# A change to a kernel

A Trainium2 kernel in raw Bass. Each change is traced through the code before it is run; then its result is given, and at the end why.

## The inputs

From the reference program:

~~~python
kernel_name = 'mk_adj_resnorm_d4_adj_512_94b99a'
~~~

The reference program's inputs, by name, type and shape:

~~~text
x: float32 [3327, 512]
adj: int32 [3327, 3327]
L0_gnn_W_self: float32 [512, 512]
L0_gnn_b_self: float32 [512]
L0_gnn_W_nb: float32 [512, 512]
L0_gnn_b_nb: float32 [512]
L0_gnn_W_comb: float32 [1024, 512]
L0_gnn_b_comb: float32 [512]
L1_gnn_W1: float32 [512, 512]
L1_gnn_b1: float32 [512]
L1_gnn_a1: float32 [512]
L1_gnn_a2: float32 [512]
L1_gnn_b2: float32 []
L2_gnn_W: float32 [8, 512, 64]
L2_gnn_a1: float32 [8, 64]
L2_gnn_a2: float32 [8, 64]
L3_gnn_W: float32 [8, 512, 64]
L3_gnn_a: float32 [8, 128]
~~~

## The kernel

This version passes the check below. Parts that the changes do not touch are left out, as marked.

~~~python
from contextlib import ExitStack
import concourse.bass as bass
from concourse import mybir
ALU = mybir.AluOpType
ACT = mybir.ActivationFunctionType
AX = mybir.AxisListType.X
F32 = mybir.dt.float32
BF16 = mybir.dt.bfloat16
F32R = mybir.dt.float32r
I32 = mybir.dt.int32
U8 = mybir.dt.uint8
RMAX = bass.bass_isa.ReduceOp.max
P = 128
BANK = 512
N = 3327
T = -(-N // P)
NP = T * P
LAST = N - (T - 1) * P
D = 512
C = D // P
# ... lines 21 to 25 left out
class Chain:
    def __init__(self, eng, sem):
        self.eng, self.sem, self.base, self.n = eng, sem, 0, 0
    def at(self, base):
        self.base, self.n = base, 0
    def link(self, ins):
        ins.then_inc(self.sem, 1)
        self.n += 1
        self.eng.wait_ge(self.sem, self.base + self.n)
def each_tile(eng, step):
    with eng.Fori(0, T // 2 - 1) as pair:
        for p in range(2):
            step(pair * 2 + p, p, 2)
    for p in range(2):
        step(T - 2 + p, p, 1 - p)
def row_tile(dram, t):
    return dram.rearrange("(t p) d -> t p d", p=P)[t]
def gnn_kernel(nc, x, adj, L0_gnn_W_self, L0_gnn_b_self, L0_gnn_W_nb, L0_gnn_b_nb, L0_gnn_W_comb, L0_gnn_b_comb,
               L1_gnn_W1, L1_gnn_b1, L1_gnn_a1, L1_gnn_a2, L1_gnn_b2, L2_gnn_W, L2_gnn_a1, L2_gnn_a2,
# ... lines 45 to 61 stand in the diff
                 a2=L1_gnn_a2.rearrange("(h o) -> h o", h=1), b1=L1_gnn_b1, b2=L1_gnn_b2, elu=True),
            dict(H=8, W=head(L2_gnn_W), a1=L2_gnn_a1, a2=L2_gnn_a2, b1=None, b2=None, elu=True),
            dict(H=8, W=head(L3_gnn_W), a1=L3_gnn_a[:, 0:64], a2=L3_gnn_a[:, 64:128], b1=None, b2=None, elu=False),
        ]
        for n, layer in enumerate(layers, 1):
            with ExitStack() as whole:
                m.attention_state(nc, whole, f"L{n}", layer["H"])
                with ExitStack() as s:
                    project(nc, s, m, f"L{n}", layer)
                m.end_stage()
                with ExitStack() as s:
                    if layer["H"] == 1:
                        attend_one_head(nc, s, m, f"L{n}")
                    else:
                        attend_heads(nc, s, m, f"L{n}", layer["H"])
                m.end_stage()
                if layer["H"] > 1:
                    with ExitStack() as s:
                        finish_heads(nc, s, m, f"L{n}", layer["H"], layer["elu"], out if n == len(layers) else None)
                    m.end_stage()
class Memory:
# ... lines 83 to 89 stand in the diff
        self.stats = sb("stats", [P, T, 6], F32)
        self.y = dram("y_scratch", [NP, D])
        self.x = dram("x_scratch", [NP, D])
        self.self_part = dram("self_scratch", [NP, D])
        self.h = dram("h_scratch", [NP, D])
        self.rows = dram("r_scratch", [8, NP])
        self.num = dram("num_scratch", [T, 8, 64, P])
        self.den = dram("den_scratch", [T, 8, P])
        self.nc, self.stage_sems = nc, []
    def sem(self, name):
        self.stage_sems.append(self.nc.alloc_semaphore(name=name))
        return self.stage_sems[-1]
    def end_stage(self):
        self.nc.clear_and_free_semaphores(self.stage_sems)
        self.stage_sems = []
        self.nc.all_engine_barrier()
    def attention_state(self, nc, ctx, name, H):
        sb = lambda n, s, d: ctx.enter_context(nc.sbuf_tensor(f"{name}_{n}", s, d))
        self.u = sb("u", [P, H, T], F32)
        self.b = sb("b", [P, H, T], F32)
# ... lines 110 to 116 stand in the diff
        ps = lambda n, s: s2.enter_context(nc.psum_tensor(n, s, F32))
        space = m.zs[:].rearrange("p t s d -> p (t s d)").bitcast(F32)
        size = 2 * C * D
        w_in, wT, wc = (space[:, n * size:(n + 1) * size].rearrange("p (w c n) -> p w c n", w=2, c=C) for n in range(3))
        bias_col = sb("bias_col", [P, 2, C])
        bias_wide = sb("bias_wide", [P, 2, C, P])
        bias_comb = sb("bias_comb", [P, D])
        ones = sb("ones_row", [P, P])
# ... lines 125 to 133 stand in the diff
                sp.dma_start(w_in[:, 0], w_self.rearrange("(c p) n -> p c n", p=P)).then_inc(loaded, 16)
                sp.dma_start(w_in[:, 1], w_nb.rearrange("(c p) n -> p c n", p=P)).then_inc(loaded, 16)
                sp.dma_start(wc[:, 0], w_comb[0:D].rearrange("(c p) n -> p c n", p=P)).then_inc(loaded, 16)
                sp.dma_start(wc[:, 1], w_comb[D:2 * D].rearrange("(c p) n -> p c n", p=P)).then_inc(loaded, 16)
                with nc.allow_non_contiguous_dma("two small bias columns"):
                    sp.dma_start(bias_col[:, 0], b_self.rearrange("(c p) -> p c", p=P)).then_inc(loaded, 16)
                    sp.dma_start(bias_col[:, 1], b_nb.rearrange("(c p) -> p c", p=P)).then_inc(loaded, 16)
                sp.dma_start(bias_comb[:], b_comb.partition_broadcast(P)).then_inc(loaded, 16)
                sp.wait_ge(loaded, 7 * 16)
            @block.gpsimd
            def _(pool):
                nc.gpsimd.memset(m.ident[:], 0.0).then_inc(zeroed, 1)
                nc.gpsimd.memset(m.identb[:], 0.0).then_inc(zeroed, 1)
                pool.wait_ge(zeroed, 2)
                for t in (m.ident, m.identb):
                    nc.gpsimd.affine_select(out=t[:], in_=t[:], compare_op=ALU.not_equal, fill=1.0, base=0,
                                            pattern=[[-1, P]], channel_multiplier=1).then_inc(ident_ready, 1)
            @block.vector
            def _(dve):
                nc.vector.memset(ones[:], 1.0).then_inc(wide, 1)
                dve.wait_ge(wide, 1)
                dve.wait_ge(loaded, 7 * 16)
                for w in range(2):
                    for c in range(C):
# ... lines 158 to 165 stand in the diff
            def _(act):
# ... lines 167 to 172 stand in the diff
                pe.wait_ge(loaded, 7 * 16)
                for n in range(2 * C):
                    w, c = n // C, n % C
                    if n >= 2:
                        pe.wait_ge(copied, n - 1)
                    for k in range(C):
                        last = nc.tensor.transpose(pT[:, n % 2, k * P:(k + 1) * P],
                                                   w_in[:, w, k, c * P:(c + 1) * P], m.ident[:])
                    last.then_inc(transposed, 1)
                pe.wait_ge(copied, 2 * C)
                for n in range(2 * C):
                    w, k = n // C, n % C
                    if n >= 2:
                        pe.wait_ge(product_used, n - 1)
                    for c in range(C):
                        last = nc.tensor.matmul(pF[:, n % 2], wT[:, w, c, k * P:(k + 1) * P], wc[:, w, c],
                                                start=c == 0, stop=c == C - 1)
                    last.then_inc(product, 1)
                pe.wait_ge(wide, 2 * C + 1)
                for n in range(2 * C):
# ... lines 193 to 210 stand in the diff
        def _(sp):
            sp.wait_ge(cleared, 1)
            def load(t, p, left):
                sp.wait_ge(transposed, t + 1)
                if not left:
                    sp.dma_start(x_in[0:LAST, p], x[(T - 1) * P:N]).then_inc(x_here[p], 16)
                else:
                    full = x[0:(T - 1) * P].rearrange("(t p) d -> t p d", p=P)
                    sp.dma_start(x_in[:, p], full[t]).then_inc(x_here[p], 16)
            each_tile(sp, load)
        @block.gpsimd
        def _(pool):
            nc.gpsimd.memset(x_in[:], 0.0).then_inc(cleared, 1)
        @block.tensor
        def _(pe):
            def transposes(t, p):
                pe.wait_ge(x_here[p], (t - p) * 8 + 16)
                pe.wait_ge(xT_ready, t + 1)
                for c in range(C):
                    last = nc.tensor.transpose(pT[:, p, c * P:(c + 1) * P], x_in[:, p, c * P:(c + 1) * P], m.ident[:])
                last.then_inc(transposed, 1)
            def products(t, p, left):
                if left:
# ... lines 234 to 257 stand in the diff
                act.wait_ge(z_ready, t + 3)
                nc.scalar.activation(m.zs[:, t, 0], pZ[:, p], ACT.Copy).then_inc(z_top, 1)
                act.wait_ge(self_made, t + 3)
                act.dma_start(row_tile(m.self_part, t), self_out[:, p]).then_inc(stored[p], 16)
            copy_xT(0, 0)
            each_tile(act, step)
            for p in range(2):
                act.wait_ge(stored[p], 16 * (T // 2 + 1))
        @block.vector
        def _(dve):
            dve.sem_inc(self_made, 2)
            dve.sem_inc(pZ_read, 2)
# ... lines 270 to 276 stand in the diff
                nc.vector.tensor_tensor(self_out[:, p], pS[:, p], m.fold_bias[:], ALU.add).then_inc(self_made, 1)
                dve.wait_ge(z_top, t + 1)
                nc.vector.tensor_tensor(rest[:, p], pZ[:, p], m.zs[:, t, 0], ALU.subtract).then_inc(pZ_read, 1)
                dve.wait_ge(pZ_read, t + 3)
                own.link(nc.vector.tensor_copy(m.zs[:, t, 1], rest[:, p]))
                nc.vector.tensor_tensor(m.zs[:, t, 2], rest[:, p], m.zs[:, t, 1], ALU.subtract)
            each_tile(dve, step)
def aggregate(nc, ctx, m, x, adj):
    sb = lambda n, s, d=F32: ctx.enter_context(nc.sbuf_tensor(n, s, d))
    HALF = NP // 2
    GROUP = 8
    GROUPS = -(-T // GROUP)
    adj_in = sb("ag_adj", [P, 2, HALF], I32)
    masked = sb("ag_masked", [P, NP], BF16)
# ... lines 291 to 297 left out
    pT = ctx.enter_context(nc.psum_tensor("ag_pT", [P, GROUPS, GROUP, P], BF16))
    pA = ctx.enter_context(nc.psum_tensor("ag_pA", [P, 2, BANK], F32))
    adj_here = [m.sem(f"ag_adj_here{h}") for h in range(2)]
    cleared, adj_masked, transposed, maskT_ready, stored_mask, aggregated, pA_read, rows_here, rows_used, y_ready, \
        y_stored, chain = (m.sem("ag_" + n) for n in (
            "cleared", "adj_masked", "transposed", "maskT_ready", "stored_mask", "aggregated", "pA_read", "rows_here",
            "rows_used", "y_ready", "y_stored", "chain"))
    with nc.Block() as block:
        @block.sync
        def _(sp):
            sp.wait_ge(cleared, 2)
            def load(t, p, left):
                for h in range(2):
                    cols = HALF if h == 0 else N - HALF
                    sp.wait_ge(adj_masked, t * 2 + h + 1)
                    if not left:
                        sp.dma_start(adj_in[0:LAST, h, 0:cols], adj[(T - 1) * P:N, h * HALF:h * HALF + cols])\
                          .then_inc(adj_here[h], 16)
                    else:
                        full = adj[0:(T - 1) * P].rearrange("(t p) j -> t p j", p=P)
# ... lines 318 to 321 left out
        def _(pool):
            pool.memset(x_in[:], 0.0).then_inc(cleared, 1)
            def step(t, p, left):
                pool.wait_ge(maskT_ready, (t + 2) * GROUPS)
                nc.gpsimd.tensor_copy(m.mask[:, :, bass.ts(t, P)], maskT[:, p]).then_inc(stored_mask, 1)
# ... lines 327 to 329 left out
        def _(act):
            act.wait_ge(cleared, 2)
            def rows(t, left):
                act.wait_ge(rows_used, t + 1)
                if not left:
# ... lines 335 to 339 left out
            def copies(t, p):
                act.wait_ge(aggregated, t + 1)
                act.wait_ge(stored_mask, t + 1)
                for g in range(GROUPS):
                    k = min(GROUP, T - g * GROUP)
                    act.wait_ge(transposed, t * GROUPS + g + 1)
                    nc.scalar.activation(maskT[:, p, g * GROUP:g * GROUP + k], pT[:, g, 0:k],
                                         ACT.Copy).then_inc(maskT_ready, 1)
# ... lines 348 to 358 left out
        def _(pe):
            def transposes(t, p):
                for g in range(GROUPS):
# ... lines 362 to 365 left out
                    for c in range(k):
                        last = nc.tensor.transpose(pT[:, g, c], masked[:, bass.ts(g * GROUP + c, P)], m.identb[:])
                    last.then_inc(transposed, 1)
            def step(t, p, left):
# ... lines 370 to 373 left out
                for j in range(T):
                    for part in range(3):
                        last = nc.tensor.matmul(pA[:, p], maskT[:, p, j], m.zs[:, j, part],
                                                start=j == 0 and part == 0, stop=j == T - 1 and part == 2)
                last.then_inc(aggregated, 1)
# ... lines 379 to 382 left out
        def _(dve):
            own = Chain(dve, chain)
            nc.vector.memset(adj_in[:], 0).then_inc(cleared, 1)
# ... lines 386 to 389 left out
            def mask_rows(t):
                if not isinstance(t, int) or t > 0:
                    dve.wait_ge(transposed, t * GROUPS)
                for h in range(2):
                    dve.wait_ge(adj_here[h], (t + 1) * 16)
                    nc.vector.tensor_scalar(masked[:, h * HALF:(h + 1) * HALF], adj_in[:, h], 0.0, 0.0, ALU.is_gt,
                                            ALU.add, accum_out=degree[:, t, h:h + 1]).then_inc(adj_masked, 1)
            def step(t, p, left):
                if left >= 2:
                    mask_rows(t + 2)
                own.at(t * 5)
                dve.wait_ge(adj_masked, t * 2 + 4)
                own.link(nc.vector.tensor_tensor(small[:, 0:1], degree[:, t, 0:1], degree[:, t, 1:2], ALU.add))
                own.link(nc.vector.tensor_scalar(m.empty[:, bass.ts(t, 1)], small[:, 0:1], 0.0, None, ALU.is_equal))
# ... lines 404 to 407 left out
                nc.vector.scalar_tensor_tensor(out=part[:], in0=pA[:, p], scalar=small[:, 1:2], in1=self_in[:],
                                               op0=ALU.mult, op1=ALU.add).then_inc(pA_read, 1)
# ... lines 410 to 419 left out
def load_moments(nc, dve, own, m, mean, rstd, work, std_ready):
# ... lines 421 to 423 left out
    own.link(v.tensor_tensor(work[:], st[:, :, 1], st[:, :, 4], ALU.subtract))
    own.link(v.tensor_scalar(mean[:], mean[:], 0.5, None, ALU.mult))
    own.link(v.tensor_scalar(work[:], work[:], 0.5, None, ALU.mult))
    own.link(v.tensor_tensor(work[:], work[:], work[:], ALU.mult))
    own.link(v.tensor_tensor(rstd[:], st[:, :, 2], st[:, :, 5], ALU.add))
    own.link(v.tensor_scalar(rstd[:], rstd[:], 1.0 / D, EPS, ALU.mult, ALU.add))
    own.link(v.tensor_tensor(work[:], work[:], rstd[:], ALU.add))
    std_ready(work)
MOMENT_LINKS = 8
def project(nc, ctx, m, name, layer):
    H, b1, b2 = layer["H"], layer["b1"], layer["b2"]
    O = D // H
    PARTS = 2 if H > 1 else 1
    ROWS = H * T // PARTS
    sb = lambda n, s, d=F32: ctx.enter_context(nc.sbuf_tensor(f"{name}p_{n}", s, d))
    ps = lambda n, s: ctx.enter_context(nc.psum_tensor(f"{name}p_{n}", s, F32))
    W = sb("W", [P, C, D])
    a1, a2 = sb("a1", [P, H, O]), sb("a2", [P, H, O])
# ... lines 442 to 448 stand in the diff
    f1, f2, R = sb("f1", [P, H, T]), sb("f2", [P, H, T]), sb("R", [P, H, T])
    f2_top, f2_max = sb("f2_top", [P, H]), sb("f2_max", [P, H])
    mean, rstd, shift, work = (sb(n, [P, T]) for n in ("mean", "rstd", "shift", "work"))
    over_n = sb("over_n", [P, P])
    rT = sb("rT", [P, 2, P])
    pT, pH = ps("pT", [P, 2, BANK]), ps("pH", [P, 2, BANK])
    pR, pM = ps("pR", [P, 2, BANK]), ps("pM", [P, BANK])
# ... lines 456 to 473 stand in the diff
                sp.dma_start(b1_wide[:], b1.partition_broadcast(P)).then_inc(loaded, 16)
                sp.dma_start(b2_wide[:], b2.partition_broadcast(P)).then_inc(loaded, 16)
            def load(t, p, left):
                sp.wait_ge(x_ready, t + 1)
                sp.dma_start(y_in[:, p], row_tile(m.y, t)).then_inc(y_here[p], 16)
            each_tile(sp, load)
            for q in range(PARTS):
                sp.wait_ge(rows_out, q + 1)
                heads = m.rows[q * (H // PARTS):(q + 1) * (H // PARTS)]
                sp.dma_start(heads.rearrange("h (t p) -> (h t) p", p=P), rT[0:ROWS, q]).then_inc(rows_stored, 16)
            sp.wait_ge(rows_stored, 16 * PARTS)
        @block.gpsimd
        def _(pool):
            own = Chain(pool, summed)
            nc.gpsimd.memset(h_sum[:], 0.0).then_inc(sum_start, 1)
            pool.wait_ge(sum_start, 1)
            def step(t, p, left):
                pool.wait_ge(h_ready, t + 3)
                own.at(t + 2)
                rows = P if left else LAST
                own.link(nc.gpsimd.tensor_tensor(h_sum[0:rows], h_sum[0:rows], h_out[0:rows, p], ALU.add))
            each_tile(pool, step)
            pool.wait_ge(tops, 1)
            nc.gpsimd.partition_all_reduce(f2_max[:], f2_top[:], P, RMAX).then_inc(maxed, 1)
        @block.tensor
        def _(pe):
            def transposes(t, p):
                pe.wait_ge(x_ready, t + 3)
                pe.wait_ge(xT_ready, t + 1)
                for c in range(C):
                    last = nc.tensor.transpose(pT[:, p, c * P:(c + 1) * P], x_out[:, p, c * P:(c + 1) * P], m.ident[:])
                last.then_inc(transposed, 1)
# ... lines 506 to 519 stand in the diff
            pe.wait_ge(exps, 3)
            flat = R[:].rearrange("p h t -> p (h t)")
            for q in range(PARTS):
# ... lines 523 to 531 stand in the diff
                act.wait_ge(x_stored[p], (t - p) * 8 + 16)
                nc.scalar.activation(x_out[:, p], y_in[:, p], ACT.Identity, scale=rstd[:, bass.ts(t, 1)],
                                     bias=shift[:, bass.ts(t, 1)]).then_inc(x_ready, 1)
                act.wait_ge(x_ready, t + 3)
                act.dma_start(row_tile(m.x, t), x_out[:, p]).then_inc(x_stored[p], 16)
# ... lines 537 to 543 stand in the diff
                if b1 is None:
                    act.wait_ge(projected, t + 3)
                    act.wait_ge(f_done, t * 2 + 2)
                    act.wait_ge(summed, t + 1)
                    act.wait_ge(h_stored[p], (t - p) * 8 + 16)
                    nc.scalar.activation(h_out[:, p], pH[:, p], ACT.Copy).then_inc(h_ready, 1)
                if left >= 2:
                    copy_xT(t + 2, p)
                act.wait_ge(h_ready, t + 3)
                act.dma_start(row_tile(m.h, t), h_out[:, p]).then_inc(h_stored[p], 16)
            act.wait_ge(moments_ready, 1)
            for t in range(2):
                normalise(t, t)
            for t in range(2):
                copy_xT(t, t)
# ... lines 559 to 562 left out
            for n, t in enumerate((m.b, m.u, R)):
                act.wait_ge(args, n + 1)
                nc.scalar.activation(t[:, 0:H], t[:, 0:H], ACT.Exp).then_inc(exps, 1)
        @block.vector
        def _(dve):
            v = nc.vector
            own = Chain(dve, chain)
            own.link(v.memset(over_n[:], 1.0 / N))
            dve.sem_inc(x_ready, 2)
            dve.sem_inc(projected, 2)
            dve.sem_inc(transposed, 2)
            dve.sem_inc(h_ready, 2)
            dve.sem_inc(f_done, 4)
            dve.sem_inc(summed, 2)
            for p in range(2):
                dve.sem_inc(x_stored[p], 16)
                dve.sem_inc(h_stored[p], 16)
            def std(w):
                dve.sem_inc(var_ready, 1)
            load_moments(nc, dve, own, m, mean, rstd, work, std)
            dve.wait_ge(std_ready, 1)
# ... lines 584 to 608 stand in the diff
            wide = lambda a: a[:].rearrange("p (h o) -> p h o", o=1).broadcast_to([P, H, T])
            own.link(v.tensor_tensor(f2[:], f2[:], wide(f2_max), ALU.subtract))
            v.tensor_scalar(m.b[:, 0:H], f2[:], B_SHIFT, None, ALU.add).then_inc(args, 1)
            v.tensor_scalar(m.u[:, 0:H], f2[:], -(1 - SLOPE), -U_SHIFT, ALU.mult, ALU.add).then_inc(args, 1)
            own.link(v.tensor_tensor(f1[:], f1[:], wide(f2_max), ALU.add))
            if b2 is not None:
                own.link(v.tensor_scalar(f1[:], f1[:], b2_wide[:], None, ALU.add))
            own.link(v.tensor_scalar(f1[:], f1[:], 1 - SLOPE, -U_SHIFT, ALU.mult, ALU.add))
            v.tensor_scalar(R[:], f1[:], R_TOP, None, ALU.min).then_inc(args, 1)
            dve.wait_ge(meaned, 1)
            v.tensor_copy(m.mean_h[:], pM[:])
            for q in range(PARTS):
                dve.wait_ge(rowsT, q + 1)
                v.tensor_copy(rT[0:ROWS, q], pR[0:ROWS, q, 0:P]).then_inc(rows_out, 1)
class Finish:
    def __init__(self, nc, sb, m, name, elu):
# ... lines 625 to 630 left out
        self.x_here = [m.sem(f"{name}_x_here{p}") for p in range(2)]
        self.y_stored = [m.sem(f"{name}_y_stored{p}") for p in range(2)]
        self.shared, self.negated, self.exped, self.y_ready, self.acc_read, self.chain, self.chain2 = (
            m.sem(f"{name}_{n}") for n in ("shared", "negated", "exped", "y_ready", "acc_read", "chain", "chain2"))
    def start(self, dve):
# ... lines 636 to 638 left out
        self.own, self.own2 = Chain(dve, self.chain), Chain(dve, self.chain2)
# ... lines 640 to 655 left out
    def divide(self, dve, t, p, den, pieces):
        v, m, own, share = self.nc.vector, self.m, self.own, self.share[:, p]
        own.at(t * 2)
        heads = den.shape[1]
        own.link(v.tensor_scalar(self.rden[:, 0:heads], den, m.empty[:, bass.ts(t, 1)], None, ALU.add))
        own.link(v.reciprocal(self.rden[:, 0:heads], self.rden[:, 0:heads]))
        if heads == 1:
            for to, num in pieces:
                last = v.tensor_scalar(share[:, to], num, self.rden[:, 0:1], None, ALU.mult)
        else:
            r = self.rden[:, 0:heads].rearrange("p (h o) -> p h o", o=1).broadcast_to([P, heads, D // heads])
            last = v.tensor_tensor(share.rearrange("p (h o) -> p h o", h=heads),
                                   pieces.rearrange("p (h o) -> p h o", h=heads), r, ALU.mult)
        last.then_inc(self.acc_read, 1)
        dve.wait_ge(self.acc_read, t + 3)
        v.scalar_tensor_tensor(out=share, in0=m.mean_h[:], scalar=m.empty[:, bass.ts(t, 1)], in1=share,
                               op0=ALU.mult, op1=ALU.add).then_inc(self.shared, 1)
    def residual(self, dve, t, p):
        v, m, own, share, neg = self.nc.vector, self.m, self.own2, self.share[:, p], self.neg[:, p]
# ... lines 675 to 688 left out
def attend_one_head(nc, ctx, m, name):
    sb = lambda n, s, d=F32: ctx.enter_context(nc.sbuf_tensor(f"{name}a_{n}", s, d))
    W = 2 * P
    CH = T // 2
    HALF = D // 2
    R = sb("R", [P, 2, W])
# ... lines 695 to 697 left out
    w_high = sb("w_high", [P, 2, W], F32R)
    w_low = sb("w_low", [P, 2, W], F32R)
# ... lines 700 to 702 left out
    acc = ctx.enter_context(nc.psum_tensor(f"{name}a_acc", [P, 2, 2, 2, BANK], F32))
    v_here, r_here, x_here, y_stored = ([m.sem(f"{name}a_{n}{p}") for p in range(2)] for n in (
        "v_here", "r_here", "x_here", "y_stored"))
    b_cut, v_cut, v_ready, w_ready, high_ready, low_ready, w_used, dens, scaled, shared, negated, exped, lifted, y_ready, \
        counted = (m.sem(f"{name}a_{n}") for n in (
# ... lines 708 to 716 left out
    with nc.Block() as block:
        @block.sync
        def _(sp):
            def load_R(c, cp):
                sp.dma_start(R[:, cp], m.rows[0][bass.ts(c, W)].partition_broadcast(P)).then_inc(r_here[cp], 16)
# ... lines 722 to 739 left out
        def _(act):
            def cut_values(j):
                act.wait_ge(v_here[j % 2], (j // 2 + 1) * 16)
                nc.scalar.activation(V_high[:, j, 0:D], rows[:, j % 2], ACT.Copy, scale=m.b[:, 0, j:j + 1]).then_inc(v_cut, 1)
            def cut_weights(c, j):
                act.wait_ge(w_ready, c * T + j + 1)
                act.wait_ge(w_used, c * T + j + 1)
                nc.scalar.activation(w_high[:, j % 2], weights[:, j % 2], ACT.Copy).then_inc(high_ready, 1)
# ... lines 748 to 757 left out
            def chunk(c, cp):
                for j in range(T):
                    cut_weights(c, j)
                    for i in range(2):
                        t, at = (c - 1) * 2 + i, j - 11 * i
# ... lines 763 to 768 left out
            act.sem_inc(high_ready, 2)
# ... lines 770 to 782 left out
        def _(pe):
            def chunk(c, cp, first=False):
                pe.wait_ge(lifted, c * 2)
                for j in range(T):
                    if first:
                        pe.wait_ge(v_ready, j + 3)
                    for part, w_part, ready in ((0, w_high, high_ready), (1, w_low, low_ready)):
                        pe.wait_ge(ready, c * T + j + 3)
                        for i in range(2):
                            w = w_part[:, j % 2, i * P:(i + 1) * P]
                            for values in (V_high, V_low)[:2 - part]:
# ... lines 794 to 796 left out
                                last = nc.tensor.matmul(acc[:, cp, i, 1, 0:HALF + 2], w, values[:, j, HALF:D + 2],
                                                        start=starts, stop=ends)
                    last.then_inc(w_used, 1)
# ... lines 800 to 804 left out
        def _(dve):
# ... lines 806 to 815 left out
            v.tensor_tensor(V_low[:, :, D:D + 2], b, V_high[:, :, D:D + 2].bitcast(F32), ALU.subtract).then_inc(b_cut, 1)
            def make(c, cp, j):
                if j == 0:
                    dve.wait_ge(r_here[cp], (c - cp) * 8 + 16)
                dve.wait_ge(high_ready, c * T + j + 1)
                dve.wait_ge(low_ready, c * T + j + 1)
                v.scalar_tensor_tensor(out=weights[:, j % 2], in0=R[:, cp], scalar=m.u[:, 0, j:j + 1],
                                       in1=m.mask[:, j, bass.ts(c, W)], op0=ALU.max, op1=ALU.mult).then_inc(w_ready, 1)
            def cut_weights(c, j):
                dve.wait_ge(high_ready, c * T + j + 3)
                dve.wait_ge(w_used, c * T + j + 1)
                v.tensor_tensor(w_low[:, j % 2], weights[:, j % 2], w_high[:, j % 2].bitcast(F32),
                                ALU.subtract).then_inc(low_ready, 1)
            def cut_values(j):
                dve.wait_ge(v_cut, j + 1)
                v.scalar_tensor_tensor(out=V_low[:, j, 0:D], in0=rows[:, j % 2], scalar=m.b[:, 0, j:j + 1],
                                       in1=V_high[:, j, 0:D].bitcast(F32), op0=ALU.mult,
                                       op1=ALU.subtract).then_inc(v_ready, 1)
# ... lines 834 to 839 left out
            def scale(t, cp, i):
                dve.wait_ge(dens, t * 2 + 2)
                v.tensor_scalar(share(cp, i), share(cp, i), rden[:, i:i + 1], None, ALU.mult).then_inc(scaled, 1)
            def mean(t, cp, i):
                dve.wait_ge(scaled, t + 1)
                v.scalar_tensor_tensor(out=share(cp, i), in0=halves(m.mean_h[:]), scalar=m.empty[:, bass.ts(t, 1)],
                                       in1=share(cp, i), op0=ALU.mult, op1=ALU.add).then_inc(shared, 1)
# ... lines 847 to 876 left out
def attend_heads(nc, ctx, m, name, H):
    O = D // H
    PER, PICK = 5, (1, 3)
    GROUPS = T // PER
    split = [PER * g + q for g in range(GROUPS) for q in PICK]
    HALF, BANKS, RING = NP // 2, 4, 4
    WIDTH = HALF // BANKS
    UNITS = 2 * H
    sb = lambda n, s, d=F32: ctx.enter_context(nc.sbuf_tensor(f"{name}a_{n}", s, d))
    R = sb("R", [P, 2, HALF])
# ... lines 887 to 890 left out
    w_high = sb("w_high", [P, 2, HALF], F32R)
    w_low = sb("w_low", [P, 2, HALF], F32R)
    sums = sb("sums", [P, HALF])
    acc = ctx.enter_context(nc.psum_tensor(f"{name}a_acc", [P, 2, BANKS, BANK], F32))
    r_here = [m.sem(f"{name}a_r_here{p}") for p in range(2)]
    v_here = [m.sem(f"{name}a_v_here{p}") for p in range(2)]
    v_scaled, v_cut, v_ready, w_ready, w_used, high_ready, low_ready, evacuated, stored = (
        m.sem(f"{name}a_{n}") for n in ("v_scaled", "v_cut", "v_ready", "w_ready", "w_used", "high_ready", "low_ready",
# ... lines 899 to 910 left out
    with nc.Block() as block:
# ... lines 912 to 923 left out
        def _(pool):
            with pool.Fori(0, H // 2) as pair:
                for hp in range(2):
                    for q in range(len(PICK)):
                        whole, high, low = cut_parts(hp, q)
                        pool.wait_ge(v_cut, (pair * 2 + hp) * len(PICK) + q + 1)
                        nc.gpsimd.tensor_tensor(low, whole, high.bitcast(F32), ALU.subtract).then_inc(v_ready, 1)
        @block.vector
        def _(dve):
            dve.sem_inc(w_ready, 2 * T)
            def unit(n, h, half, hp):
                def cut(j):
                    s = split.index(j)
                    dve.wait_ge(high_ready, n * len(split) + s + 1)
                    nc.vector.tensor_tensor(w_low[:, s % 2], weights[:, (half * T + j) % RING],
                                            w_high[:, s % 2].bitcast(F32), ALU.subtract).then_inc(low_ready, 1)
                dve.wait_ge(r_here[half], h * 16 + 16)
                for j in range(T):
                    dve.wait_ge(w_used, (n + 4) * T + j + 1 - RING)
                    nc.vector.scalar_tensor_tensor(out=weights[:, (half * T + j) % RING], in0=R[:, half],
                                                   scalar=m.u[:, h, j:j + 1],
                                                   in1=m.mask[:, j, half * HALF:(half + 1) * HALF],
                                                   op0=ALU.max, op1=ALU.mult).then_inc(w_ready, 1)
# ... lines 947 to 950 left out
        def _(pe):
            pe.sem_inc(w_used, 4 * T)
            def unit(n, h, half, hp):
# ... lines 954 to 956 left out
                for j in range(T):
# ... lines 958 to 965 left out
                    for v, w in products:
                        for k in range(BANKS):
                            last = nc.tensor.matmul(acc[0:O + 1, half, k, 0:WIDTH], v, w[:, k * WIDTH:(k + 1) * WIDTH],
                                                    start=j == 0, stop=j == T - 1)
                    last.then_inc(w_used, 1)
            each_unit(pe, unit)
        @block.scalar
        def _(act):
            act.sem_inc(evacuated, 2 * BANKS)
            act.sem_inc(stored, 32)
            def evacuate(n, h, half):
                act.wait_ge(stored, n * 32 + 32)
                act.wait_ge(w_used, (n + 5) * T)
                for k in range(BANKS):
                    nc.scalar.activation(sums[0:O + 1, k * WIDTH:(k + 1) * WIDTH], acc[0:O + 1, half, k, 0:WIDTH],
                                         ACT.Copy).then_inc(evacuated, 1)
# ... lines 982 to 985 left out
            def scale_values(h, hp, tiles):
                for j in tiles:
                    if j == 0:
                        act.wait_ge(v_here[hp], (h - hp) * 8 + 16)
                        nc.scalar.activation(V[:, hp, :, O:O + 1], m.b[:, h].rearrange("p (t o) -> p t o", o=1),
                                             ACT.Copy).then_inc(v_scaled, 1)
                    nc.scalar.activation(V[:, hp, j, 0:O], V[:, hp, j, 0:O], ACT.Copy,
                                         scale=m.b[:, h, j:j + 1]).then_inc(v_scaled, 1)
            def cut_values(h, hp):
                act.wait_ge(v_scaled, (h + 1) * (T + 1))
                for q in range(len(PICK)):
                    whole, high, _ = cut_parts(hp, q)
                    nc.scalar.activation(high, whole, ACT.Copy).then_inc(v_cut, 1)
            def unit(n, h, half, hp):
                first, last = isinstance(n, int) and n == 0, isinstance(n, int) and n == UNITS - 1
                for s, j in enumerate(split):
# ... lines 1002 to 1010 left out
                    nc.scalar.activation(w_high[:, s % 2], weights[:, (half * T + j) % RING], ACT.Copy).then_inc(high_ready, 1)
# ... lines 1012 to 1021 left out
def finish_heads(nc, ctx, m, name, H, elu, out):
    O = D // H
    sb = lambda n, s, d=F32: ctx.enter_context(nc.sbuf_tensor(f"{name}f_{n}", s, d))
# ... lines 1025 to 1033 left out
    here = [m.sem(f"{name}f_here{p}") for p in range(2)]
    out_stored = [m.sem(f"{name}f_out_stored{p}") for p in range(2)]
    turned, halves, var_ready, std_ready, normal, chain3 = (m.sem(f"{name}f_{n}") for n in (
        "turned", "halves", "var_ready", "std_ready", "normal", "chain3"))
    with nc.Block() as block:
# ... lines 1039 to 1048 left out
        def _(pe):
            pe.sem_inc(turned, 2)
            def turn(t, p, left):
# ... lines 1052 to 1055 left out
                nc.tensor.transpose(pD[:, p, 0:H], den[:, p], m.ident[0:H, 0:H]).then_inc(turned, 1)
            each_tile(pe, turn)
        @block.scalar
        def _(act):
            def step(t, p, left):
# ... lines 1061 to 1065 left out
                act.wait_ge(var_ready, t + 1)
                nc.scalar.activation(std[:, p:p + 1], std[:, p:p + 1], ACT.Sqrt).then_inc(std_ready, 1)
# ... lines 1068 to 1080 left out
        def _(dve):
# ... lines 1082 to 1092 left out
            def variance(t, p):
                st, one = m.stats[:, t], slice(p, p + 1)
                v.tensor_tensor(mean[:, one], st[:, 1:2], st[:, 4:5], ALU.add).then_inc(halves, 1)
                v.tensor_tensor(spread[:, one], st[:, 1:2], st[:, 4:5], ALU.subtract).then_inc(halves, 1)
                v.tensor_tensor(squares[:, one], st[:, 2:3], st[:, 5:6], ALU.add).then_inc(halves, 1)
                dve.wait_ge(halves, t * 6 + 3)
                v.tensor_scalar(mean[:, one], mean[:, one], 0.5, None, ALU.mult).then_inc(halves, 1)
                v.scalar_tensor_tensor(out=spread[:, one], in0=spread[:, one], scalar=0.25, in1=spread[:, one],
                                       op0=ALU.mult, op1=ALU.mult).then_inc(halves, 1)
                v.tensor_scalar(squares[:, one], squares[:, one], 1.0 / D, EPS, ALU.mult, ALU.add).then_inc(halves, 1)
                dve.wait_ge(halves, t * 6 + 6)
                v.tensor_tensor(std[:, one], squares[:, one], spread[:, one], ALU.add).then_inc(var_ready, 1)
            def normalise(t, p):
                own.at(t)
                dve.wait_ge(std_ready, t + 1)
                own.link(v.reciprocal(rstd[:, p:p + 1], std[:, p:p + 1]))
                dve.wait_ge(out_stored[p], (t - p) * 8 + 16)
                v.tensor_scalar(x_out[:, p], fin.y[:, p], mean[:, p:p + 1], rstd[:, p:p + 1], ALU.subtract,
                                ALU.mult).then_inc(normal, 1)
# ... lines 1112 to 1127 left out
def kernel(**inputs):
# ... lines 1129 to 1133 left out
    arrays, args = {}, []
    for name in _INS:
        a = _np.ascontiguousarray(inputs[name]).reshape(_np.shape(inputs[name]) or (1,))
        arrays[f"in_{name}"] = a
        args.append(nc.dram_tensor(f"in_{name}", a.shape, _mybir.dt.from_np(a.dtype), kind="ExternalInput").ap())
# ... lines 1139 to 1142 left out
~~~

## The check

Each version is built for the chip and then run in the instruction-level simulator with its race detector on. The run must end, and the outputs must be finite and agree with the reference within bounds. A version can fail by a data race, a semaphore race, a deadlock, NaN or inf, wrong values, a read of memory that it has not written, or a refusal by the build. The simulator fills memory that was never written with NaN and refuses most reads of bytes that still belong to an earlier tile.

## Change 1, to the kernel above

~~~diff
--- before.py
+++ after.py
@@ -45,17 +45,23 @@
                L3_gnn_W, L3_gnn_a, out):
     with ExitStack() as ctx:
         m = Memory(nc, ctx)
-        with ExitStack() as first:
-            m.zs = first.enter_context(nc.sbuf_tensor("zs", [P, T, 3, D], BF16))
-            with ExitStack() as s:
-                fold_weights(nc, s, m, L0_gnn_W_self, L0_gnn_b_self, L0_gnn_W_nb, L0_gnn_b_nb,
-                             L0_gnn_W_comb, L0_gnn_b_comb)
-                m.end_stage()
-                project_input(nc, s, m, x)
+        z_parts = lambda stack, name: stack.enter_context(nc.sbuf_tensor(name, [P, T, 3, D], BF16))
+        with ExitStack() as s:
+            m.fold_high, m.fold_low = (s.enter_context(nc.sbuf_tensor(n, [P, 2, C, D], F32R)) for n in (
+                "fold_high", "fold_low"))
+            rest_of_mask = T * NP - 2 * (2 * C * D * 4)
+            s.enter_context(nc.sbuf_tensor("until_mask_end", [P, rest_of_mask], U8))
+            m.zs = z_parts(s, "zs_made")
+            fold_weights(nc, s, m, L0_gnn_W_self, L0_gnn_b_self, L0_gnn_W_nb, L0_gnn_b_nb,
+                         L0_gnn_W_comb, L0_gnn_b_comb)
             m.end_stage()
-            with ExitStack() as s:
-                aggregate(nc, s, m, x, adj)
-            m.end_stage()
+            project_input(nc, s, m, x)
+        m.end_stage()
+        m.mask = ctx.enter_context(nc.sbuf_tensor("mask", [P, T, NP], U8))
+        with ExitStack() as s:
+            m.zs = z_parts(s, "zs")
+            aggregate(nc, s, m, x, adj)
+        m.end_stage()
         head = lambda w: w.rearrange("h d o -> d h o")
         layers = [
             dict(H=1, W=L1_gnn_W1, a1=L1_gnn_a1.rearrange("(h o) -> h o", h=1),
@@ -83,7 +89,6 @@
     def __init__(self, nc, ctx):
         sb = lambda n, s, d: ctx.enter_context(nc.sbuf_tensor(n, s, d))
         dram = lambda n, s: nc.dram_tensor(n, s, F32, kind="Internal").ap()
-        self.mask = sb("mask", [P, T, NP], U8)
         self.ident = sb("ident", [P, P], F32)
         self.identb = sb("identb", [P, P], BF16)
         self.empty = sb("empty", [P, T], F32)
@@ -110,7 +115,6 @@
         self.mean_h = sb("mean_h", [P, D], F32)
 def fold_weights(nc, ctx, m, w_self, b_self, w_nb, b_nb, w_comb, b_comb):
     sb = lambda n, s, d=F32: ctx.enter_context(nc.sbuf_tensor(n, s, d))
-    m.fold = sb("fold", [P, 2, C, D])
     m.fold_bias = sb("fold_bias", [P, D])
     with ExitStack() as s2:
         sb = lambda n, s, d=F32: s2.enter_context(nc.sbuf_tensor(n, s, d))
@@ -125,9 +129,9 @@
         pT = ps("pT", [P, 2, BANK])
         pF = ps("pF", [P, 2, BANK])
         pB = ps("pB", [P, BANK])
-        loaded, zeroed, ident_ready, wide, transposed, copied, product, product_used, bias_done, done = (
+        loaded, zeroed, ident_ready, wide, transposed, copied, product, high_done, product_used, bias_done, done = (
             m.sem("fw_" + n) for n in ("loaded", "zeroed", "ident", "wide", "transposed", "copied", "product",
-                                       "product_used", "bias_done", "done"))
+                                       "high_done", "product_used", "bias_done", "done"))
         with nc.Block() as block:
             @block.sync
             def _(sp):
@@ -158,8 +162,9 @@
                         nc.vector.tensor_scalar(bias_wide[:, w, c], ones[:], bias_col[:, w, c:c + 1], None,
                                                 ALU.mult).then_inc(wide, 1)
                 for n in range(2 * C):
-                    dve.wait_ge(product, n + 1)
-                    nc.vector.tensor_copy(m.fold[:, n // C, n % C], pF[:, n % 2]).then_inc(product_used, 1)
+                    dve.wait_ge(high_done, n + 1)
+                    nc.vector.tensor_tensor(m.fold_low[:, n // C, n % C], pF[:, n % 2],
+                                            m.fold_high[:, n // C, n % C].bitcast(F32), ALU.subtract).then_inc(product_used, 1)
                 dve.wait_ge(bias_done, 1)
                 nc.vector.tensor_tensor(m.fold_bias[:], pB[:], bias_comb[:], ALU.add).then_inc(done, 1)
             @block.scalar
@@ -167,6 +172,9 @@
                 for n in range(2 * C):
                     act.wait_ge(transposed, n + 1)
                     nc.scalar.activation(wT[:, n // C, n % C], pT[:, n % 2], ACT.Copy).then_inc(copied, 1)
+                for n in range(2 * C):
+                    act.wait_ge(product, n + 1)
+                    nc.scalar.activation(m.fold_high[:, n // C, n % C], pF[:, n % 2], ACT.Copy).then_inc(high_done, 1)
             @block.tensor
             def _(pe):
                 pe.wait_ge(ident_ready, 2)
@@ -193,18 +201,24 @@
                     last = nc.tensor.matmul(pB[:], bias_wide[:, n // C, n % C], wc[:, n // C, n % C],
                                             start=n == 0, stop=n == 2 * C - 1)
                 last.then_inc(bias_done, 1)
+def product_in_parts(nc, out, xT_high, xT_low, w_high, w_low):
+    parts = [(xT_high, w_high), (xT_high, w_low), (xT_low, w_high)]
+    for n, (a, w) in enumerate(parts):
+        for c in range(C):
+            last = nc.tensor.matmul(out, a[:, c], w[:, c], start=n == 0 and c == 0, stop=n == 2 and c == C - 1)
+    return last
 def project_input(nc, ctx, m, x):
     sb = lambda n, s, d=F32: ctx.enter_context(nc.sbuf_tensor(n, s, d))
     ps = lambda n, s: ctx.enter_context(nc.psum_tensor(n, s, F32))
     x_in = sb("pi_x", [P, 2, D])
-    xT = sb("pi_xT", [P, 2, C, P])
+    xT_high, xT_low = sb("pi_xT_high", [P, 2, C, P], F32R), sb("pi_xT_low", [P, 2, C, P], F32R)
     self_out = sb("pi_self", [P, 2, D])
     rest = sb("pi_rest", [P, 2, D])
     pT, pS, pZ = ps("pi_pT", [P, 2, BANK]), ps("pi_pS", [P, 2, BANK]), ps("pi_pZ", [P, 2, BANK])
     x_here = [m.sem(f"pi_x_here{p}") for p in range(2)]
     stored = [m.sem(f"pi_stored{p}") for p in range(2)]
-    cleared, transposed, xT_ready, self_ready, self_made, z_ready, z_top, pZ_read, chain = (
-        m.sem("pi_" + n) for n in ("cleared", "transposed", "xT_ready", "self_ready", "self_made", "z_ready", "z_top",
+    cleared, transposed, high_ready, xT_ready, self_ready, self_made, z_ready, z_top, pZ_read, chain = (
+        m.sem("pi_" + n) for n in ("cleared", "transposed", "high_ready", "xT_ready", "self_ready", "self_made", "z_ready", "z_top",
                                    "pZ_read", "chain"))
     with nc.Block() as block:
         @block.sync
@@ -234,24 +248,21 @@
                     transposes(t + 1, 1 - p)
                 pe.wait_ge(xT_ready, t + 3)
                 pe.wait_ge(self_made, t + 1)
-                for c in range(C):
-                    last = nc.tensor.matmul(pS[:, p], xT[:, p, c], m.fold[:, 0, c], start=c == 0, stop=c == C - 1)
-                last.then_inc(self_ready, 1)
+                product_in_parts(nc, pS[:, p], xT_high[:, p], xT_low[:, p], m.fold_high[:, 0], m.fold_low[:, 0])\
+                    .then_inc(self_ready, 1)
                 pe.wait_ge(pZ_read, t + 1)
-                for c in range(C):
-                    last = nc.tensor.matmul(pZ[:, p], xT[:, p, c], m.fold[:, 1, c], start=c == 0, stop=c == C - 1)
-                last.then_inc(z_ready, 1)
+                product_in_parts(nc, pZ[:, p], xT_high[:, p], xT_low[:, p], m.fold_high[:, 1], m.fold_low[:, 1])\
+                    .then_inc(z_ready, 1)
             pe.sem_inc(transposed, 2)
             pe.sem_inc(z_ready, 2)
             transposes(0, 0)
             each_tile(pe, products)
         @block.scalar
         def _(act):
-            act.sem_inc(xT_ready, 2)
             def copy_xT(t, p):
                 act.wait_ge(transposed, t + 3)
                 act.wait_ge(z_ready, t + 1)
-                nc.scalar.activation(xT[:, p].rearrange("p c i -> p (c i)"), pT[:, p], ACT.Copy).then_inc(xT_ready, 1)
+                nc.scalar.activation(xT_high[:, p].rearrange("p c i -> p (c i)"), pT[:, p], ACT.Copy).then_inc(high_ready, 1)
             def step(t, p, left):
                 if left:
                     copy_xT(t + 1, 1 - p)
@@ -270,7 +281,15 @@
             for p in range(2):
                 dve.sem_inc(stored[p], 16)
             own = Chain(dve, chain)
+            dve.sem_inc(xT_ready, 2)
+            def cut_xT(t, p):
+                dve.wait_ge(high_ready, t + 1)
+                flat = lambda a: a[:, p].rearrange("p c i -> p (c i)")
+                nc.vector.tensor_tensor(flat(xT_low), pT[:, p], flat(xT_high).bitcast(F32), ALU.subtract).then_inc(xT_ready, 1)
+            cut_xT(0, 0)
             def step(t, p, left):
+                if left:
+                    cut_xT(t + 1, 1 - p)
                 own.at(t)
                 dve.wait_ge(self_ready, t + 1)
                 dve.wait_ge(stored[p], (t - p) * 8 + 16)
@@ -442,7 +461,8 @@
     b1_wide = sb("b1", [P, D])
     b2_wide = sb("b2", [P, 1])
     y_in, x_out = sb("y", [P, 2, D]), sb("x", [P, 2, D])
-    xT = sb("xT", [P, 2, C, P])
+    W_high, W_low = sb("W_high", [P, C, D], F32R), sb("W_low", [P, C, D], F32R)
+    xT_high, xT_low = sb("xT_high", [P, 2, C, P], F32R), sb("xT_low", [P, 2, C, P], F32R)
     h_out = sb("h", [P, 2, D])
     prod = sb("prod", [P, 2, D])
     h_sum = sb("h_sum", [P, D])
@@ -456,18 +476,18 @@
     y_here = [m.sem(f"{name}p_y_here{p}") for p in range(2)]
     x_stored = [m.sem(f"{name}p_x_stored{p}") for p in range(2)]
     h_stored = [m.sem(f"{name}p_h_stored{p}") for p in range(2)]
-    loaded, var_ready, std_ready, moments_ready, x_ready, transposed, xT_ready, projected, h_ready, f_done, summed, sum_start, \
-        tops, maxed, args, exps, rowsT, rows_out, rows_stored, meaned, chain = (m.sem(f"{name}p_{n}") for n in (
-            "loaded", "var_ready", "std_ready", "moments_ready", "x_ready", "transposed", "xT_ready", "projected", "h_ready", "f_done",
-            "summed", "sum_start", "tops", "maxed", "args", "exps", "rowsT", "rows_out", "rows_stored", "meaned",
+    W_here, loaded, W_cut, W_ready, var_ready, std_ready, moments_ready, x_ready, transposed, high_ready, xT_ready, projected, \
+        h_ready, f_done, summed, sum_start, tops, maxed, args, exps, rowsT, rows_out, rows_stored, meaned, chain = (m.sem(f"{name}p_{n}") for n in (
+            "W_here", "loaded", "W_cut", "W_ready", "var_ready", "std_ready", "moments_ready", "x_ready", "transposed",
+            "high_ready", "xT_ready", "projected", "h_ready", "f_done", "summed", "sum_start", "tops", "maxed", "args", "exps", "rowsT", "rows_out", "rows_stored", "meaned",
             "chain"))
-    n_loads = C + 2 + (2 if b1 is not None else 0)
+    n_loads = 2 + (2 if b1 is not None else 0)
     with nc.Block() as block:
         @block.sync
         def _(sp):
             for c in range(C):
                 sp.dma_start(W[:, c].rearrange("p (h o) -> p h o", h=H) if H > 1 else W[:, c],
-                             layer["W"][c * P:(c + 1) * P]).then_inc(loaded, 16)
+                             layer["W"][c * P:(c + 1) * P]).then_inc(W_here, 16)
             sp.dma_start(a1[:], layer["a1"].partition_broadcast(P)).then_inc(loaded, 16)
             sp.dma_start(a2[:], layer["a2"].partition_broadcast(P)).then_inc(loaded, 16)
             if b1 is not None:
@@ -506,14 +526,12 @@
             def step(t, p, left):
                 pe.wait_ge(xT_ready, t + 3)
                 pe.wait_ge(h_ready, t + 1)
-                for c in range(C):
-                    last = nc.tensor.matmul(pH[:, p], xT[:, p, c], W[:, c], start=c == 0, stop=c == C - 1)
-                last.then_inc(projected, 1)
+                product_in_parts(nc, pH[:, p], xT_high[:, p], xT_low[:, p], W_high, W_low).then_inc(projected, 1)
                 if left >= 2:
                     transposes(t + 2, p)
-            pe.wait_ge(loaded, 16 * n_loads)
             transposes(0, 0)
             transposes(1, 1)
+            pe.wait_ge(W_ready, 1)
             each_tile(pe, step)
             pe.wait_ge(summed, T + 2)
             nc.tensor.matmul(pM[:], over_n[:], h_sum[:], start=True, stop=True).then_inc(meaned, 1)
@@ -523,9 +541,10 @@
                 nc.tensor.transpose(pR[0:ROWS, q, 0:P], flat[:, q * ROWS:(q + 1) * ROWS], m.ident[:]).then_inc(rowsT, 1)
         @block.scalar
         def _(act):
-            act.sem_inc(xT_ready, 2)
             act.wait_ge(var_ready, 1)
             nc.scalar.activation(work[:], work[:], ACT.Sqrt).then_inc(std_ready, 1)
+            act.wait_ge(W_here, C * 16)
+            nc.scalar.activation(W_high[:], W[:], ACT.Copy).then_inc(W_cut, 1)
             def normalise(t, p):
                 act.wait_ge(y_here[p], (t - p) * 8 + 16)
                 act.wait_ge(transposed, t + 1)
@@ -537,7 +556,7 @@
             def copy_xT(t, p):
                 act.wait_ge(transposed, t + 3)
                 act.wait_ge(projected, t + 1)
-                nc.scalar.activation(xT[:, p].rearrange("p c i -> p (c i)"), pT[:, p], ACT.Copy).then_inc(xT_ready, 1)
+                nc.scalar.activation(xT_high[:, p].rearrange("p c i -> p (c i)"), pT[:, p], ACT.Copy).then_inc(high_ready, 1)
             def step(t, p, left):
                 if left >= 2:
                     normalise(t + 2, p)
@@ -584,25 +603,41 @@
             own.link(v.reciprocal(rstd[:], work[:]))
             v.scalar_tensor_tensor(out=shift[:], in0=mean[:], scalar=-1.0, in1=rstd[:], op0=ALU.mult,
                                    op1=ALU.mult).then_inc(moments_ready, 1)
+            dve.sem_inc(xT_ready, 2)
+            dve.wait_ge(W_cut, 1)
+            v.tensor_tensor(W_low[:], W[:], W_high[:].bitcast(F32), ALU.subtract).then_inc(W_ready, 1)
+            before = MOMENT_LINKS + 2
+            def cut_xT(t, p):
+                dve.wait_ge(high_ready, t + 1)
+                flat = lambda a: a[:, p].rearrange("p c i -> p (c i)")
+                v.tensor_tensor(flat(xT_low), pT[:, p], flat(xT_high).bitcast(F32), ALU.subtract).then_inc(xT_ready, 1)
+            for t in range(2):
+                cut_xT(t, t)
             dve.wait_ge(loaded, 16 * n_loads)
-            before = MOMENT_LINKS + 2
             def step(t, p, left):
                 if b1 is not None:
                     dve.wait_ge(projected, t + 3)
                     dve.wait_ge(summed, t + 1)
                     dve.wait_ge(h_stored[p], (t - p) * 8 + 16)
                     v.tensor_tensor(h_out[:, p], pH[:, p], b1_wide[:], ALU.add).then_inc(h_ready, 1)
+                if left >= 2:
+                    cut_xT(t + 2, p)
                 dve.wait_ge(h_ready, t + 3)
                 own.at(t * 2 + before)
                 flat = lambda a: a[:].rearrange("p h o -> p (h o)")
                 dve.wait_ge(f_done, t * 2 + 4)
+                if H == 1:
+                    for n, (a, f) in enumerate(((a1, f1), (a2, f2))):
+                        v.scalar_tensor_tensor(out=prod[:, n], in0=h_out[:, p], scalar=1.0, in1=flat(a), op0=ALU.mult,
+                                               op1=ALU.mult, accum_out=f[:, 0, bass.ts(t, 1)]).then_inc(f_done, 1)
+                    return
                 own.link(v.tensor_tensor(prod[:, 0], h_out[:, p], flat(a1), ALU.mult))
                 own.link(v.tensor_tensor(prod[:, 1], h_out[:, p], flat(a2), ALU.mult))
                 for n, f in enumerate((f1, f2)):
                     v.tensor_reduce(f[:, :, t], prod[:, n].rearrange("p (h o) -> p h o", h=H), AX,
                                     ALU.add).then_inc(f_done, 1)
             each_tile(dve, step)
-            own.at(T * 2 + before)
+            own.at((T * 2 if H > 1 else 0) + before)
             dve.wait_ge(f_done, 2 * T + 4)
             v.tensor_reduce(f2_top[:], f2[:], AX, ALU.max).then_inc(tops, 1)
             dve.wait_ge(maxed, 1)
~~~

### Trace

1. The hunks, in order.
- `gnn_kernel`: `fold_high`, `fold_low` (F32R) and a pad `until_mask_end` are allocated, then `zs_made`. That scope closes; `mask` and a new tensor `zs` are allocated before `aggregate`.
- `Memory`: `mask` removed.
- `fold_weights`: `fold` removed; semaphore `high_done` added; ACT copies `pF` to `fold_high`, DVE writes `fold_low`.
- `product_in_parts`: 12 F32R matmuls into one bank.
- `project_input`: `xT_high`, `xT_low`, `high_ready`; `pS`, `pZ` made in parts; the seed and increments of `xT_ready` move to DVE `cut_xT`.
- `project`: `W_high`, `W_low`, `xT_high`, `xT_low`; `W_here`, `W_cut`, `W_ready`, `high_ready`; `n_loads` drops by C; PE's `loaded` wait replaced by `W_ready`; an `accum_out` path for H == 1; `own.at` base changed.

2. Sizes. T = 26, NP = 3328. `mask` is 26·3328 = 86528 bytes per partition. Each fold tensor is 2·4·512·4 = 16384 bytes, so `rest_of_mask` = 86528 − 32768 = 53760. The three tensors fill exactly the mask's size, and `zs_made` (26·3·512·2 = 79872 bytes) follows. The first scope also holds `fold_bias` (2048) and the `project_input` tiles: 4096 for `x_in`, 2·4096 for the xT parts, 4096 each for `self_out` and `rest`. Before, `fold` cost 16384 on top of the mask; now that is gone and only 4096 is added, so this stage shrinks. In `project` the growth is 8192·2 + 4096 with `zs` freed, which is small.

3. `fold_weights`. PE: `pe.wait_ge(product_used, n - 1)` before reusing `pF[:, n % 2]`. ACT waits `product >= n + 1`, reads the bank and raises `high_done`. DVE waits `high_done >= n + 1`, reads the same bank and `fold_high`, and raises `product_used`. For n = 2, PE needs `product_used >= 1`, which is DVE done with bank 0, after ACT. For n = 7, PE needs 6, and DVE's read of n = 5 in bank 1 is done. ACT reading n + 1 while DVE reads n touches the other bank. ACT's second loop follows all 8 `copied` increments, which PE needs before the products, so no cycle arises. `m.end_stage()` separates this from `project_input`.

4. `project_input`, semaphores. Seeds: `transposed` 2, `z_ready` 2, `xT_ready` 2 (now from DVE), `high_ready` 0.
- Tile 0: the transpose brings `transposed` to 3; `copy_xT(0,0)` waits 3 and raises `high_ready` to 1; `cut_xT(0,0)` waits 1 and raises `xT_ready` to 3; PE's `pe.wait_ge(xT_ready, t + 3)` passes.
- Reuse of `pT[:, p]`: `transposes(t)` waits `xT_ready >= t + 1`, the cut of t − 2, which follows ACT's copy of t − 2. Both readers are finished.
- Overwriting `xT_low[:, p]` for tile t: DVE waits `high_ready >= t + 1`. That copy waited `z_ready >= t + 1`, the last matmul of tile t − 2. The Trainium skill, "TensorE: Matmul & The Clock Gate", states that matmuls complete in program order, so all readers of the slot are done.
- Cycle? DVE step t begins with `cut_xT(t + 1)`. It needs ACT's `copy_xT(t + 1)` at the start of ACT step t, which needs the transpose of t + 1, issued first in PE's `products(t)`, and `z_ready >= t + 2` (tile t − 1). ACT step t − 1 ended on `self_made >= t + 2`, made in DVE step t − 1. All of these lie earlier. The last trip, t = 25 with `left` 0, skips the cut and the copy alike.

5. Operands. `cut_xT` has one PSUM input and one SBUF input; the Trainium skill, "PSUM — Partial Sum Buffer", allows a VectorE instruction at most one PSUM tensor input. F32R tensors are written by ACT copies and DVE subtracts, never by a DMA. `product_in_parts` sets `start` only at n = 0, c = 0 and `stop` only on the twelfth matmul, with 512 fp32 columns, one bank per group. The dropped low·low term is second order in the rounding residue.

6. `project`, loads. `W_here` counts 4 DMAs and is waited at the full 64. `loaded` is waited at the full 16·`n_loads` (64 for layer 1, 32 otherwise). DVE reads `W` after `W_cut`, which follows `W_here`. PE now reads only `W_high`, `W_low`, behind `W_ready`. The removed `loaded` wait guarded only `W` on PE.

7. `project`, order. DVE raises `moments_ready` before waiting `W_cut`. ACT raises `W_cut`, then normalises tiles 0 and 1 and copies them, so `cut_xT(0)` and `cut_xT(1)` are fed. In step t, DVE's `cut_xT(t + 2)` needs ACT's `copy_xT(t + 2)`. That needs `transposed >= t + 5`, issued by PE after product t once `x_ready >= t + 5` and `xT_ready >= t + 3` hold, and `projected >= t + 3`. With `b1` None, ACT's `h_out` copy precedes it and waits `f_done >= 2t + 2`, the seed or DVE step t − 2. With `b1`, DVE raises `h_ready` before the cut. No wait looks forward.

8. H == 1 path. No `own.link` runs inside the loop, so `chain` stays at `before` = 10, and `own.at(0 + before)` matches. `f_done` still rises by 2 per tile to 4 + 52 = 56 = 2T + 4. `prod[:, n]` is rewritten after `f_done >= 2t + 4`, both instructions of tile t − 1. The accumulator output sums the products along the 512 columns into `f[:, 0, t]`.

9. Who writes `zs` before `aggregate` reads it? The last writers are in `project_input`: `nc.scalar.activation(m.zs[:, t, 0], pZ[:, p], ACT.Copy)` and the DVE writes to `m.zs[:, t, 1]` and `m.zs[:, t, 2]`. At that time `m.zs` is `zs_made`. The `with ExitStack() as s` block then closes and frees `zs_made`. Next comes `m.zs = z_parts(s, "zs")`, a fresh tensor. The reader is `nc.tensor.matmul(pA[:, p], maskT[:, p, j], m.zs[:, j, part], ...)`, first at t = 0, j = 0, part = 0. In the passing version one tensor, held by `first`, spanned writer and reader. Some lines of `aggregate` are left out, but no hunk touches them, and in the passing version `zs` was only its input.

10. The pad of step 2 is meant to place `zs` at base + 86528, the address of `zs_made`. If it lands there, the bytes were last written under `zs_made`, an earlier tensor, and the simulator refuses most reads of bytes that still belong to an earlier tile. If it lands elsewhere, the bytes belong to other freed tensors or were never written. Either way the first read of `zs` has no writer under that name.

11. `mask` reuses the bytes of `fold_high`, `fold_low` and the pad after `m.end_stage()`. Pool writes `m.mask[:, :, bass.ts(t, P)]` for all 26 tiles before any attention stage reads it, so that reuse is covered.

12. Weighing. Steps 3 to 8 close every new wait and slot reuse in the first two stages and in `project`. The one fault is the read of `zs` in `aggregate`, certain on every schedule and met before any later layer runs. The forecast is a refused read of memory still holding another tensor's data, at the first aggregation matmul.

Verdict before the run: it reads memory that it has not written, or goes out of bounds (chance of passing: 14 in 100).

### Result

The version read memory that it had not written, or went out of bounds.

~~~text
RuntimeError: Attempt to read data for sbuf tensor zs (id: 25) accessed memory that's potentially conflicting with
  - zs_made (line 48, 
~~~

## Trying a fix

Step 9 found the fault. `zs` (id 25) is the new tensor that `aggregate` reads; `zs_made`, of line 48, is the freed one that `project_input` wrote. The message is cut there. A repair can keep one `zs` handle over both stages, with fold parts and mask still fitting.

~~~diff
--- before.py
+++ after.py
@@ -46,21 +46,18 @@
     with ExitStack() as ctx:
         m = Memory(nc, ctx)
-        z_parts = lambda stack, name: stack.enter_context(nc.sbuf_tensor(name, [P, T, 3, D], BF16))
-        with ExitStack() as s:
-            m.fold_high, m.fold_low = (s.enter_context(nc.sbuf_tensor(n, [P, 2, C, D], F32R)) for n in (
-                "fold_high", "fold_low"))
-            rest_of_mask = T * NP - 2 * (2 * C * D * 4)
-            s.enter_context(nc.sbuf_tensor("until_mask_end", [P, rest_of_mask], U8))
-            m.zs = z_parts(s, "zs_made")
-            fold_weights(nc, s, m, L0_gnn_W_self, L0_gnn_b_self, L0_gnn_W_nb, L0_gnn_b_nb,
-                         L0_gnn_W_comb, L0_gnn_b_comb)
+        m.mask = ctx.enter_context(nc.sbuf_tensor("mask", [P, T, NP], U8))
+        with ExitStack() as first:
+            m.zs = first.enter_context(nc.sbuf_tensor("zs", [P, T, 3, D], BF16))
+            with ExitStack() as s:
+                m.fold_high, m.fold_low = (s.enter_context(nc.sbuf_tensor(n, [P, 2, C, D], F32R)) for n in (
+                    "fold_high", "fold_low"))
+                fold_weights(nc, s, m, L0_gnn_W_self, L0_gnn_b_self, L0_gnn_W_nb, L0_gnn_b_nb,
+                             L0_gnn_W_comb, L0_gnn_b_comb)
+                m.end_stage()
+                project_input(nc, s, m, x)
             m.end_stage()
-            project_input(nc, s, m, x)
-        m.end_stage()
-        m.mask = ctx.enter_context(nc.sbuf_tensor("mask", [P, T, NP], U8))
-        with ExitStack() as s:
-            m.zs = z_parts(s, "zs")
-            aggregate(nc, s, m, x, adj)
-        m.end_stage()
+            with ExitStack() as s:
+                aggregate(nc, s, m, x, adj)
+            m.end_stage()
         head = lambda w: w.rearrange("h d o -> d h o")
         layers = [
@@ -211,8 +208,7 @@
     sb = lambda n, s, d=F32: ctx.enter_context(nc.sbuf_tensor(n, s, d))
     ps = lambda n, s: ctx.enter_context(nc.psum_tensor(n, s, F32))
-    x_in = sb("pi_x", [P, 2, D])
+    spare = m.mask[:].rearrange("p t n -> p (t n)").bitcast(F32)
+    x_in, self_out, rest = (spare[:, n * 2 * D:(n + 1) * 2 * D].rearrange("p (b d) -> p b d", b=2) for n in range(3))
     xT_high, xT_low = sb("pi_xT_high", [P, 2, C, P], F32R), sb("pi_xT_low", [P, 2, C, P], F32R)
-    self_out = sb("pi_self", [P, 2, D])
-    rest = sb("pi_rest", [P, 2, D])
     pT, pS, pZ = ps("pi_pT", [P, 2, BANK]), ps("pi_pS", [P, 2, BANK]), ps("pi_pZ", [P, 2, BANK])
     x_here = [m.sem(f"pi_x_here{p}") for p in range(2)]
~~~

One `zs` now spans its writers and readers. The fold parts stand beside the mask, and three F32 tiles of 4096 bytes borrow mask bytes that nothing uses until `aggregate`, after a barrier. The stage totals about 210900 bytes per partition, against about 212,800 usable, so space is the main risk. A byte view taken as F32 is another, and the new `accum_out` path and split products have not yet run to the end. Chance of passing: 77 in 100.

The patched version passed the check.

The check confirms one `zs` over `project_input` and `aggregate`, with the fold parts beside the mask and `x_in`, `self_out` and `rest` viewed in mask bytes. It does not confirm the total of about 210900 bytes as such, nor test either hunk alone; the patched version was not run on a chip. The patch removes the fault that the check names. It gives up the change's laying of the fold parts under the mask and keeps the split products and waits.

## Why change 1 failed

The rule comes from the check and the message: the simulator refuses most reads, under a new tensor, of bytes last written under an earlier one. In the original kernel one `zs`, held by `first`, spanned writer and reader.

Likely only the checker objects: if both addresses coincide as the arithmetic intends, the values are still in place and `m.end_stage()` orders the stages. The allocator is not printed, and neither version was run on a chip.

The trace in hindsight. Step 9 decided it, by asking who writes `zs` under that name; step 10 applied the check's rule. The message settles the open branch of step 10: `zs` overlaps `zs_made`, though it does not show that the addresses coincide exactly. Step 9 rested on left-out lines of `aggregate`, as it said, and its first read at t = 0, j = 0, part = 0 is likely rather than named by the message. Step 8's count of 10 links also rested partly on left-out lines. The patched version keeps the waits of steps 3 to 8, which supports those closures in the simulator only.

To carry over. When a change closes an SBUF scope and reallocates a tensor under a new name, check that the new tensor is written before its first read. Padding it onto the old address does not satisfy the simulator for most reads, so data left in place in SBUF from one stage to the next should be read through the tensor that wrote it, for example one tensor that stays alive across both; otherwise the new tensor has to be written again, for example from DRAM, before it is read.
